# A change to a kernel

A Trainium2 kernel in raw Bass. Each change is traced through the code before it is run; then its result is given, and at the end why.

## The inputs

The reference program's inputs, by name, type and shape:

~~~text
x: float32 [32, 128, 2048]
itok_B_1_7: int32 [32]
itok_B_1_14: int32 [32]
L0_cond_weight: float32 [2048, 2048]
L0_cond_bias: float32 [2048]
L0_cond_lora_a_weights: float32 [8, 16, 2048]
L0_cond_lora_b_weights: float32 [8, 2048, 16]
L0_cond_scaling_factors: float32 [8]
L1_cond_weight: float32 [16, 2048, 2048]
~~~

## The kernel

This version passes the check below. Parts that the changes do not touch are left out, as marked.

~~~python
from contextlib import ExitStack
import concourse.bass as bass
from concourse import mybir
F32 = mybir.dt.float32
F32R = mybir.dt.float32r
I32 = mybir.dt.int32
ALU = mybir.AluOpType
P = 128
NB = 32
T = 16
HT = 8
G = 4
NG = 4
NQ = 8
NA = 8
RANK = 16
NW = 16
C1 = 4
NU = 8
K = 7
LORA_K = (2, 3, 5, 6)
NRAW = 8
NWS = 4
NOST = 4
LB0 = 3
MM = 0.2267
LEAD = 8.0
SAVE_AFTER = 5
def plan_blocks():
    blocks = []
    held = []
    for g in range(NG):
        for k in range(K):
            if k in (2, 5):
                blocks.append(("LA", g, 1 if k == 2 else 3))
            late = []
            for o in range(HT):
                blocks.append(("W", g, k, o))
                if held:
                    blocks += held
                    held = []
                if k == 6:
                    late.append(("LB", g, k, o))
                    if o:
                        blocks.append(late.pop(0))
            if k in (0, 4):
                blocks.append(("LA", g, 0 if k == 0 else 2))
            held += late
        for h in range(2):
            for kc in range(C1):
                for u in range(NU):
                    for j in range(3):
                        blocks.append(("S", g, h, kc, u, j))
                        if held:
                            blocks += held
                            held = []
    return blocks
COST = {"W": 24 * MM, "LA": 16 * MM, "LB": 0.24}
LORA_COST = 0.24
def raws_of(kind, index):
# ... lines 61 to 68 left out
                [("w0", o + HT, 0), ("w0", o, 0)],
                [("scratch", 1, o), ("w0", o, 1)],
                [("w0", o + HT, 0), ("w0", o + HT, 1)]][k]
    if kind == "X":
        g, k, b = index
        b11, b21, b12, b22 = (("x", g, h, b, i) for h in range(2) for i in range(2))
        return [[b11],
# ... lines 76 to 91 left out
def saved(kind, index):
    return (kind == "W" and index[0] == 0 and index[1] in (1, 4, 5, 6)) or (kind == "X" and index[1] == 1)
def pool_steps(kind, index):
    if kind == "W":
        g, k, o = index
        steps = []
        if g == 0:
            steps = {1: ["sub"], 4: ["sub"], 5: ["sub"], 6: ["add"]}.get(k, [])
        if k in (0, 3) or (g == 0 and k in (4, 6)):
            steps = steps + ["eye"]
        return steps
    if kind == "X":
        return {1: ["sub", "add"], 3: ["sub"], 4: ["sub"], 6: ["sub"]}.get(index[1], [])
    if kind == "LA":
        return {2: ["neg"], 3: ["add"]}.get(index[1], [])
    if kind == "S":
        g, h, kc, u, j = index
        return ["eye2"] if u // 2 == kc else []
    return []
def program(nc, xt, a0, w0, w1, bt, bias, row, col, seq, half, scal, eye, out):
    blocks = plan_blocks()
    at = {b: n for n, b in enumerate(blocks)}
    ts, te, now = [], [], 0.0
# ... lines 115 to 120 left out
    slot_of = {b: n for n, b in enumerate(slots)}
    def slot_done(n):
        b = slots[n]
        return at[b[:5] + (2,)] if b[0] == "S" and b[5] == 1 else at[b]
    def half_of(g, k):
        return (g + k) % 2
    def unit_of(g, s):
        return (HT * ((g + 1) % 2) if s < HT else HT * (g % 2)) + s % HT
    def half_done(g, k):
        if k >= 2:
            return at["LA", g, (k - 2) // 2] if k in (2, 6) else at["W", g, k - 2, HT - 1]
        if g == 0:
            return None
        return at["S", g - 1, 1, C1 - 1, 3 if k == 0 else NU - 1, 2]
    def y_done(g, h, u):
        if h == 1:
            return at["S", g, 0, C1 - 1, u, 2]
        return at["W", g, 6 if u >= 4 else 5, HT - 1]
    splits = []
# ... lines 140 to 142 left out
    for g in range(NG):
        for k in range(K):
            n = half_done(g, k)
            need = ts[at["LA", g, 1 if k == 2 else 3] if k in (2, 5) else at["W", g, k, 0]]
            free = te[n] if n is not None else -42.0 + 42.0 * k
            for b in range(G):
                key = free + 0.3 + (need - free) * (b + 0.2) / 4.6
                splits.append((key, need, "X", (g, k, b)))
        for h in range(2):
            for u in range(NU):
# ... lines 153 to 163 left out
                splits.append((need - 16.0 + q, need, "BS", (g, i, q)))
    splits.sort()
    number = {(kind, *index): n for n, (_, _, kind, index) in enumerate(splits)}
    place, prior, landed, raws = [], [], [], {}
    owner = [None] * NRAW
    fills = [0] * NRAW
    saves, save_count = {}, [0] * NRAW
    pool_no, pool_total = {}, 0
    for n, (_, _, kind, index) in enumerate(splits):
        raws[n] = []
        for what in raws_of(kind, index):
# ... lines 175 to 185 left out
        for step, what in enumerate(pool_steps(kind, index)):
# ... lines 187 to 190 left out
        for i, (r, what) in enumerate(raws[n]):
# ... lines 192 to 194 left out
    for g in range(NG):
        for k in range(1, K):
            for o in range(HT):
                for part in range(2 if k in (4, 6) else 1):
                    count += 1
                    ev_no[g, k, o, part] = count
    def out_no(g, h, kc, b):
        return ((g * 2 + h) * C1 + kc) * G + b
    with ExitStack() as ctx:
        def sb(name, shape, dt=F32):
            return ctx.enter_context(nc.sbuf_tensor(name, shape, dt))
        def sem(name):
            return ctx.enter_context(nc.semaphore(name))
        ops = sb("ops", [P, 2 * HT, 2, 512], F32R)
        cb = sb("cb", [P, 4, HT, 512])
        ws = sb("ws", [P, NWS, 2, 1024], F32R)
        raw = sb("raw", [P, NRAW, 1024])
        bs = sb("bs", [P, 2, 2, 1024], F32R)
        lows = sb("lows", [P, G * P], F32R)
        ost = sb("ost", [P, NOST, 512])
        eye_s = sb("eye_s", [P, P])
        bias_s = sb("bias_s", [P, T])
        sorted_f = sb("sorted_f", [P, 3, NB])
        order_i = sb("order_i", [1, 5, NB], I32)
        mask = sb("mask", [P, NB])
        part_s = sb("part_s", [P, NB])
        half_s = sb("half_s", [P, NB])
        scal_s = sb("scal_s", [P, NA])
        first = cb[:, 3].rearrange("p o n -> p (o n)")
        wide = first[0:NB, 0:3 * P].rearrange("p (k n) -> p k n", k=3)
        table = first[0:NB, 384:387]
        row_f, same = first[0:NB, 400:432], first[0:NB, 432:464]
        earlier, key = first[0:NB, 464:496], first[0:NB, 496:528]
        odd, base = first[0:NB, 528:560], first[0:NB, 560:592]
        put, ones = first[0:NB, 592:624], first[0:NB, 624:656]
        key_col, rank = first[0:NB, 656:657], first[0:NB, 658:659]
        odd_i = first[0:NB, 660:692].bitcast(I32)
        row_i, col_i = first[0:NB, 704:736].bitcast(I32), first[0:NB, 736:738].bitcast(I32)
        seq_s = first[0:NB, 768:768 + 4 * NB]
        places, index_row, below, diag = (seq_s[:, NB * i:NB * i + NB] for i in range(4))
        index_col = first[0:NB, 900:901]
        bank = [ctx.enter_context(nc.psum_tensor(f"acc{i}", [P, 512], F32)) for i in range(8)]
        acca = bank[7]
        s_const = sem("s_const")
        s_eye = sem("s_eye")
        s_ids = sem("s_ids")
        s_ones = sem("s_ones")
        s_key = sem("s_key")
        s_count = sem("s_count")
        s_put = sem("s_put")
        s_order = sem("s_order")
        s_mask = sem("s_mask")
        s_raw = [sem(f"s_raw{i}") for i in range(NRAW)]
        s_save = [sem(f"s_save{i}") for i in range(NRAW)]
        s_pool = sem("s_pool")
        s_dadd = sem("s_dadd")
        s_hi = sem("s_hi")
        s_lo = sem("s_lo")
# ... lines 253 to 258 left out
        w0_sums = nc.dram_tensor("w0_sums", (4, HT, P, 1024), F32).ap()
        x_sums = nc.dram_tensor("x_sums", (NG, G, P, 1024), F32).ap()
        sum_of = {1: 0, 4: 1, 5: 2, 6: 3}
        def raw_tile(n, i):
            kind, index = splits[n][2:4]
            t = raw[:, place[raws[n][i][0]], :]
            if kind == "BS":
                return t[0:2 * RANK]
            return t[:, 0:512] if kind == "LA" else t
        def cube(g, h, u):
            return cb[:, 2 * h + u // 4, 2 * u % HT:2 * u % HT + 2, :]
        def bank_of(b):
            if b[0] in ("W", "LB"):
                _, g, k, o = b
                return bank[o % 4] if k == 6 else bank[4 + (HT * k + o) % 3]
            return None
        def l1_bank(h, kc, b):
            return bank[(0 if (h * C1 + kc) % 2 else 4) + b]
        scalar_tasks, vector_tasks, stores = [], [], []
        for n, (key_, _, kind, index) in enumerate(splits):
            scalar_tasks.append((key_, n, "hi", index))
            vector_tasks.append((key_ + 1.2, n, "lo", index))
            if n in dadd_no:
                vector_tasks.append((key_ - 0.5, n, "dadd", index))
        vector_tasks.append((10.0, 0, "mask", None))
        for g in range(NG):
            for i in range(2):
                vector_tasks.append((te[at["LA", g, 2 * i + 1]] + 0.2, 2 * g + i, "low", None))
# ... lines 287 to 300 left out
        scalar_tasks.sort(key=lambda t: t[:2])
        vector_tasks.sort(key=lambda t: t[:2])
        stores.sort()
        def load_order(eng, what, q):
            top = (NB, NW, NA, 2)[what]
            lo, hi = (G * q, G * q + G) if what < 3 else (2 * q + 1, 2 * q + 2)
            _, values = nc.values_load_multi_w_load_instructions(
                order_i[0:1, what, lo:hi], engines=[eng.engine], min_val=0, max_val=top - 1)
            return values
        def load_flags(eng, what, top):
            _, values = nc.values_load_multi_w_load_instructions(
                order_i[0:1, what, 0:T], engines=[eng.engine], min_val=0, max_val=top)
            return values
        block = ctx.enter_context(nc.Block())
        @block.sync
        def _(eng):
            registers = {}
            def order(q, what):
                if (what, q) not in registers:
                    registers.pop((what, q - 4 if what == 0 else q - 2), None)
                    registers[what, q] = load_order(eng, what, q)
                return registers[what, q]
            eng.dma_start(row_i, row).then_inc(s_ids, 16)
            eng.dma_start(col_i, col).then_inc(s_ids, 16)
            eng.dma_start(first[0:NB, 768:768 + 4 * NB + 5], seq).then_inc(s_ids, 16)
            eng.dma_start(eye_s[:], eye).then_inc(s_eye, 16)
            def store(i, where):
                g, h, kc, b = where
                batch = order(2 * g + h, 0)[b]
                eng.wait_ge(s_ev1, i + 1)
                eng.dma_start(out[bass.ds(batch, 1), :, kc * 512:(kc + 1) * 512].rearrange("a p n -> (a p) n"),
                              ost[:, i % NOST, :]).then_inc(s_out[i % NOST], 16)
            def save(n):
                kind, index = splits[n][2:4]
                r, _ = saves[n]
                if n in dadd_no:
                    eng.wait_ge(s_dadd, dadd_no[n])
                else:
                    eng.wait_ge(s_pool, pool_no[n, len(pool_steps(kind, index)) - 1])
                dst = w0_sums[sum_of[index[1]], index[2]] if kind == "W" else x_sums[index[0], index[2]]
                eng.dma_start(dst, raw[:, place[r], :]).then_inc(s_save[place[r]], 16)
            stored, waiting, ordered = 0, [], False
            for r in range(len(place)):
                n, i, what = split_of[r]
                while waiting and raws[waiting[0]][-1][0] + SAVE_AFTER <= r:
                    save(waiting.pop(0))
                if prior[r] is not None:
                    m, j, _ = split_of[prior[r]]
                    while stored < len(stores) and stores[stored][0] <= splits[m][0]:
                        store(*stores[stored][1:])
                        stored += 1
                    kind, index = splits[m][2:4]
                    if j + 1 < len(raws[m]):
                        if m in dadd_no and j == 1:
                            eng.wait_ge(s_dadd, dadd_no[m])
                        else:
                            eng.wait_ge(s_pool, pool_no[m, j])
                    else:
                        eng.wait_ge(s_lo, m + 1)
                        if m in saves:
                            eng.wait_ge(s_save[place[r]], saves[m][1])
                if what[0] not in ("w0", "scratch", "t2") and not ordered:
                    ordered = True
                    eng.wait_ge(s_order, 4)
                dst, done = raw[:, place[r], :], s_raw[place[r]]
                if what[0] == "w0":
                    eng.dma_start(dst, w0[what[1], what[2]]).then_inc(done, 16)
                elif what[0] == "scratch":
                    eng.dma_start(dst, w0_sums[sum_of[what[1]], what[2]]).then_inc(done, 16)
                elif what[0] == "t2":
                    eng.dma_start(dst, x_sums[what[1], what[2]]).then_inc(done, 16)
                elif what[0] == "x":
                    _, g, h, b, ih = what
                    src = xt[bass.ds(order(2 * g + h, 0)[b], 1), ih].rearrange("a p n -> (a p) n")
                    eng.dma_start(dst, src).then_inc(done, 16)
                elif what[0] == "a0":
                    _, g, h, ih = what
                    for b in range(G):
                        src = a0[bass.ds(order(2 * g + h, 2)[b], 1), ih].rearrange("a p n -> (a p) n")
                        eng.dma_start(dst[:, P * b:P * b + P], src).then_inc(done, 16)
                elif what[0] == "bt":
                    _, g, k, q = what
                    h, oh = k // 2, k % 2
                    for b in range(2):
                        src = bt[bass.ds(order(2 * g + h, 2)[2 * q + b], 1), :, oh * 1024:(oh + 1) * 1024]
                        eng.dma_start(dst[RANK * b:RANK * (b + 1)], src.rearrange("a r n -> (a r) n"))\
                            .then_inc(done, 16)
                else:
                    _, g, h, kc, u, j = what
                    q = 2 * g + h
                    src = w1[bass.ds(order(q, 1)[j + (j > 0)], 1), kc, u].rearrange("a p n -> (a p) n")
                    cond = {"cond": order(q, 3)[0], "cond_hint": False} if j == 2 else {}
                    eng.dma_start(dst, src, **cond).then_inc(done, 16)
                if r == 3:
                    eng.dma_start(half_s[:], half).then_inc(s_const, 16)
                    eng.dma_start(scal_s[:], scal).then_inc(s_const, 16)
                    eng.dma_start(bias_s[:], bias).then_inc(s_const, 16)
                if n in saves and i + 1 == len(raws[n]):
                    waiting.append(n)
            for i in range(stored, len(stores)):
                store(*stores[i][1:])
            for k in range(NOST):
                eng.wait_ge(s_out[k], 16 * (NB * C1 // NOST))
        @block.gpsimd
        def _(eng):
            eng.memset(ones, 1.0).then_inc(s_ones, 1)
            eng.wait_ge(s_eye, 16)
            for n, (_, _, kind, index) in enumerate(splits):
                steps = pool_steps(kind, index)
                for i, step in enumerate(steps):
                    if step in ("sub", "add"):
                        for j in range(2):
                            if not (i and j == 0):
                                r = raws[n][i + j][0]
                                eng.wait_ge(s_raw[place[r]], landed[r])
                        if i:
                            eng.wait_ge(s_pool, pool_no[n, i - 1])
                        a, b = raw_tile(n, i), raw_tile(n, i + 1)
                        eng.tensor_tensor(b, b, a, ALU.subtract if step == "sub" else ALU.add).then_inc(s_pool, 1)
                        continue
                    r = raws[n][-1][0]
                    t = raw_tile(n, len(raws[n]) - 1)
                    if i:
                        eng.wait_ge(s_pool, pool_no[n, i - 1])
                    else:
                        eng.wait_ge(s_raw[place[r]], landed[r])
                    if step == "eye":
                        v = t[:, P * index[2]:P * index[2] + P]
                        eng.tensor_tensor(v, v, eye_s[:], ALU.add).then_inc(s_pool, 1)
                    elif step == "neg":
                        eng.tensor_scalar(t, t, -1.0, None, ALU.mult).then_inc(s_pool, 1)
                    else:
                        c = 2 * index[3] % 4
                        for s2 in range(2):
                            v = t[:, 512 * s2 + P * (c + s2):512 * s2 + P * (c + s2) + P]
                            ins = eng.tensor_tensor(v, v, eye_s[:], ALU.add)
                        ins.then_inc(s_pool, 1)
        def a_view(n):
            return ws[:, n % NWS, 0, :].rearrange("p (t n) -> p t n", t=HT)
        def split_views(n):
# ... lines 441 to 447 left out
                k = unit_of(g, 2 * u)
                v, hi, lo = cube(g, h, u), ops[:, k:k + 2, 0, :], ops[:, k:k + 2, 1, :]
                return [(v, hi)], [(v, hi, lo)]
            t = raw_tile(n, len(raws[n]) - 1)
            if kind == "X":
                g, k, b = index
                i = HT * half_of(g, k)
# ... lines 455 to 465 left out
        def _(eng):
            for _, n, what, index in scalar_tasks:
                if what == "ev1":
                    g, h, kc, b = index
                    if n >= NOST:
                        eng.wait_ge(s_out[n % NOST], 16 * (n // NOST))
                    eng.wait_ge(s_mm, at["S", g, h, kc, NU - 1, max(0, b - 1)] + 1)
                    eng.copy(ost[:, n % NOST, :], l1_bank(h, kc, b)[:]).then_inc(s_ev1, 1)
                    continue
                if what == "ev0":
                    g, k, o, _ = index
                    if g:
                        eng.wait_ge(s_lo, number["Y", g - 1, 0, o // 2] + 1)
                    else:
                        eng.wait_ge(s_order, 4)
                    eng.wait_ge(s_mm, at["W", g, k, o] + 1)
                    eng.copy(cb[:, 0, o, :], bank_of(("W", g, k, o))[:]).then_inc(s_v, 1)
                    continue
                kind = splits[n][2]
                if n in dadd_no:
                    eng.wait_ge(s_dadd, dadd_no[n])
                elif pool_steps(kind, index):
                    eng.wait_ge(s_pool, pool_no[n, len(pool_steps(kind, index)) - 1])
                elif raws[n]:
                    r = raws[n][-1][0]
                    eng.wait_ge(s_raw[place[r]], landed[r])
                if kind in ("W", "LA", "S"):
                    m = slot_of[(kind,) + index]
                    if m >= NWS:
                        eng.wait_ge(s_mm, slot_done(m - NWS) + 1)
                elif kind == "X":
                    m = half_done(*index[:2])
                    if m is not None:
                        eng.wait_ge(s_mm, m + 1)
                elif kind == "Y":
                    g, h, u = index
                    eng.wait_ge(s_mm, y_done(g, h, u) + 1)
                    final = ((g, 2, 2 * u + 1, 0), (g, 4, 2 * u - HT + 1, 1),
                             (g, 6, 2 * u + 1, 0), (g, 6, 2 * u - HT + 1, 1))[2 * h + u // 4]
                    eng.wait_ge(s_ev0, ev_no[final])
                elif kind == "BS":
                    g, i, q = index
                    if i >= 2:
                        eng.wait_ge(s_mm, at["W", g, LORA_K[i - 2], HT - 1] + 1)
                    elif g:
                        eng.wait_ge(s_mm, at["LB" if i else "W", g - 1, LORA_K[i + 2], HT - 1] + 1)
                for src, hi in split_views(n)[0]:
                    ins = eng.copy(hi, src)
                ins.then_inc(s_hi, 1)
        @block.vector
        def _(eng):
            eng.wait_ge(s_ids, 48)
            eng.tensor_copy(row_f, row_i).then_inc(s_key, 1)
            eng.tensor_copy(table[:, 1:3], col_i).then_inc(s_key, 1)
            eng.tensor_copy(table[:, 0:1], index_col).then_inc(s_key, 1)
            eng.wait_ge(s_key, 3)
            eng.tensor_scalar(same, row_f, table[:, 1:2], None, ALU.is_equal).then_inc(s_key, 1)
            eng.scalar_tensor_tensor(out=base, in0=row_f, scalar=float(NB), in1=index_row,
                                     op0=ALU.mult, op1=ALU.add).then_inc(s_key, 1)
            eng.tensor_copy(wide, table.unsqueeze(2).to_broadcast([NB, 3, P])).then_inc(s_key, 1)
            eng.wait_ge(s_key, 4)
            eng.tensor_tensor(earlier, same, below, ALU.mult).then_inc(s_key, 1)
            eng.wait_ge(s_count, 1)
            counted = acca[0:NB, 0:2 * NB]
            eng.tensor_copy(odd_i, counted[:, NB:2 * NB]).then_inc(s_key, 1)
            eng.wait_ge(s_key, 8)
            eng.tensor_scalar(odd_i, odd_i, 1, None, ALU.bitwise_and).then_inc(s_key, 1)
            eng.tensor_copy(key, counted[:, NB:2 * NB]).then_inc(s_key, 1)
            eng.wait_ge(s_key, 10)
            eng.tensor_tensor(key, key, odd_i, ALU.subtract).then_inc(s_key, 1)
            eng.wait_ge(s_key, 11)
            eng.tensor_tensor(key, counted[:, 0:NB], key, ALU.subtract).then_inc(s_key, 1)
            eng.wait_ge(s_key, 12)
            eng.tensor_scalar(key, key, 1.5, -2048.0, ALU.is_gt, ALU.mult).then_inc(s_key, 1)
            eng.wait_ge(s_key, 13)
            eng.tensor_tensor(key, key, base, ALU.add).then_inc(s_key, 1)
            eng.wait_ge(s_key, 14)
            eng.tensor_tensor(odd, key, diag, ALU.mult).then_inc(s_key, 1)
            eng.wait_ge(s_key, 15)
            eng.tensor_reduce(key_col, odd, mybir.AxisListType.X, ALU.add).then_inc(s_key, 1)
            eng.wait_ge(s_key, 16)
            eng.tensor_scalar(same, key, key_col[:, 0:1], None, ALU.is_lt).then_inc(s_key, 1)
            eng.wait_ge(s_key, 17)
            eng.tensor_reduce(rank, same, mybir.AxisListType.X, ALU.add).then_inc(s_key, 1)
            eng.wait_ge(s_key, 18)
            eng.tensor_scalar(put, places, rank[:, 0:1], None, ALU.is_equal).then_inc(s_key, 1)
            eng.wait_ge(s_put, 1)
            eng.tensor_copy(sorted_f[:].rearrange("p k b -> p (k b)"), acca[:, 0:3 * NB]).then_inc(s_order, 1)
            eng.wait_ge(s_order, 1)
            eng.tensor_copy(order_i[:, 0:3, :], sorted_f[0:1]).then_inc(s_order, 1)
            pairs = sorted_f[0:1, 1, :].rearrange("p (q two) -> p q two", two=2)
            eng.tensor_tensor(order_i[:, 3, 0:T], pairs[:, :, 0], pairs[:, :, 1], ALU.not_equal)\
                .then_inc(s_order, 1)
            eng.wait_ge(s_order, 3)
            eng.tensor_scalar(order_i[:, 4, 0:T], order_i[:, 3, 0:T], -3.0, 3.0, ALU.mult, ALU.add)\
                .then_inc(s_order, 1)
            idsb_f = sorted_f[:, 2, :]
            for _, n, what, index in vector_tasks:
                if what == "mask":
                    eng.wait_ge(s_const, 48)
                    eng.tensor_scalar(mask[:], idsb_f, 0.0, scal_s[:, 0:1], ALU.is_equal, ALU.mult)\
                        .then_inc(s_mask, 1)
                    for a in range(1, NA):
                        eng.tensor_scalar(part_s[:], idsb_f, float(a), scal_s[:, a:a + 1], ALU.is_equal,
                                          ALU.mult).then_inc(s_mask, 1)
                        eng.wait_ge(s_mask, 2 * a)
                        eng.tensor_tensor(mask[:], mask[:], part_s[:], ALU.add).then_inc(s_mask, 1)
                        eng.wait_ge(s_mask, 2 * a + 1)
                    eng.tensor_tensor(mask[:], mask[:], half_s[:], ALU.mult).then_inc(s_mask, 1)
                    eng.wait_ge(s_mask, 2 * NA)
                    continue
                if what == "dadd":
                    eng.wait_ge(s_pool, pool_no[n, 0])
                    r = raws[n][2][0]
                    eng.wait_ge(s_raw[place[r]], landed[r])
                    a, b = raw_tile(n, 1), raw_tile(n, 2)
                    eng.tensor_tensor(b, b, a, ALU.add).then_inc(s_dadd, 1)
# ... lines 583 to 605 left out
                if what == "ev0":
# ... lines 607 to 640 left out
                    else:
                        ins = eng.scalar_tensor_tensor(out=c22, in0=acc, scalar=hi_bias, in1=c22,
                                                       op0=ALU.add, op1=ALU.add)
                    ins.then_inc(s_ev0, 1)
                    continue
                eng.wait_ge(s_hi, n + 1)
                for src, hi, lo in split_views(n)[1]:
                    ins = eng.tensor_tensor(lo, src, hi, ALU.subtract) if hi is not None else eng.tensor_copy(lo, src)
                ins.then_inc(s_lo, 1)
        @block.tensor
        def _(eng):
            eng.wait_ge(s_ones, 1)
            eng.wait_ge(s_key, 7)
            eng.matmul(acca[0:NB, 0:NB], ones, same, start=True, stop=True)
            eng.matmul(acca[0:NB, NB:2 * NB], ones, earlier, start=True, stop=True).then_inc(s_count, 1)
            eng.wait_ge(s_key, 19)
            for k in range(3):
                ins = eng.matmul(acca[:, NB * k:NB * (k + 1)], wide[:, k, :], put, start=True, stop=True)
            ins.then_inc(s_put, 1)
            eng.wait_ge(s_order, 4)
            differ, turned = load_flags(eng, 3, 1), load_flags(eng, 4, 3)
            for blk in blocks:
                if blk[0] == "LA":
                    _, g, i = blk
                    k = (0, 2, 4, 5)[i]
                    n, h = slot_of[blk], HT * half_of(g, k)
                    eng.wait_ge(s_lo, number[blk] + 1)
                    if i % 2:
                        eng.wait_ge(s_lo, max(number["X", g, k, b] for b in range(G)) + 1)
                    elif i == 0 and g:
                        eng.wait_ge(s_ev1, out_no(g - 1, 1, 2, 3) + 1)
                    elif i == 2:
                        eng.wait_ge(s_low, 4 * g + 2)
                    for t in range(HT):
                        for w in range(2):
                            ins = eng.matmul(acca[:], a_view(n)[:, t, :], ops[:, h + t, w, :],
                                             start=(i % 2 == 0 and t == 0 and w == 0),
                                             stop=(i % 2 == 1 and t == HT - 1 and w == 1))
                    ins.then_inc(s_mm, 1)
                elif blk[0] == "W":
                    _, g, k, o = blk
                    n, h, acc = slot_of[blk] % NWS, HT * half_of(g, k), bank_of(blk)[:]
                    if o == 0 and k not in (2, 5):
                        eng.wait_ge(s_lo, max(number["X", g, k, b] for b in range(G)) + 1)
                    eng.wait_ge(s_lo, number[blk] + 1)
                    if k == 6:
                        if o >= 4:
# ... lines 688 to 699 left out
                    for t in range(HT):
                        wh, wl = ws[:, n, 0, P * t:P * t + P], ws[:, n, 1, P * t:P * t + P]
                        xh, xl = ops[:, h + t, 0, :], ops[:, h + t, 1, :]
                        eng.matmul(acc, wh, xh, start=(t == 0), stop=False)
                        eng.matmul(acc, wh, xl, start=False, stop=False)
                        if t == HT - 1 and k in (2, 3, 5):
                            i = LORA_K.index(k)
                            if o == 0:
                                eng.wait_ge(s_lo, max(number["BS", g, i, q] for q in range(2)) + 1)
                                eng.wait_ge(s_low, 4 * g + 2 * (i // 2) + 2)
                            for q in range(2):
# ... lines 711 to 713 left out
                        ins = eng.matmul(acc, wl, xh, start=False, stop=(t == HT - 1))
                    ins.then_inc(s_mm, 1)
                elif blk[0] == "LB":
                    _, g, k, o = blk
                    acc = bank_of(blk)[:]
                    if o == 0:
                        eng.wait_ge(s_lo, max(number["BS", g, 3, q] for q in range(2)) + 1)
                    eng.wait_ge(s_ev0, ev_no[g, 6, o, 0])
                    for q in range(2):
# ... lines 723 to 726 left out
                else:
# ... lines 728 to 743 left out
                    for s2 in range(2):
# ... lines 745 to 752 left out
                        for b in ((0, 1), (2,), (3,))[j]:
# ... lines 754 to 758 left out
                            ins = eng.matmul(acc, yl, wh, start=False, stop=end)
                    ins.then_inc(s_mm, 1)
def kernel(x, itok_B_1_7, itok_B_1_14, L0_cond_weight, L0_cond_bias, L0_cond_lora_a_weights,
           L0_cond_lora_b_weights, L0_cond_scaling_factors, L1_cond_weight):
# ... lines 763 to 765 left out
    c = np.ascontiguousarray
    x = np.asarray(x)
    at = np.arange(NB)
    quad, lane = at // G, at % G
    places = np.where(lane < 2, 2 * quad + lane, NB // 2 + 2 * quad + lane - 2)
    arrays = {
        "xt": c(x.reshape(NB, P, 2, HT, P).transpose(0, 2, 4, 3, 1)).reshape(NB, 2, P, HT * P),
# ... lines 773 to 776 left out
        .reshape(NW, C1, NU, P, 1024),
        "bt": c(np.asarray(L0_cond_lora_b_weights).transpose(0, 2, 1)),
        "bias": c(np.asarray(L0_cond_bias).reshape(T, P).T),
        "row": c(np.broadcast_to(np.asarray(itok_B_1_14).reshape(1, NB), (NB, NB))),
        "col": c(np.stack([np.asarray(itok_B_1_14), np.asarray(itok_B_1_7)], axis=1)),
        "seq": c(np.hstack([np.tile(places, (NB, 1)), np.tile(at, (NB, 1)), at[:, None] < at[None, :],
                            np.eye(NB), np.tile(at[:, None], (1, 5))]).astype(np.float32)),
        "half": c((np.arange(P)[:, None] % 32 // RANK == np.arange(NB)[None, :] % 2).astype(np.float32)),
        "scal": c(np.broadcast_to(np.asarray(L0_cond_scaling_factors).reshape(1, NA), (P, NA))),
        "eye": np.eye(P, dtype=np.float32),
    }
    nc = bacc.Bacc("TRN2", target_bir_lowering=False, num_devices=1, dynamic_dma_scratch_size=1024)
    aps = {name: nc.dram_tensor(name, a.shape, mybir.dt.from_np(a.dtype), kind="ExternalInput").ap()
           for name, a in arrays.items()}
    o = nc.dram_tensor("out", (NB, P, T * P), F32, kind="ExternalOutput").ap()
# ... lines 792 to 795 left out
~~~

## The check

Each version is built for the chip and then run in the instruction-level simulator with its race detector on. The run must end, and the outputs must be finite and agree with the reference within bounds. A version can fail by a data race, a semaphore race, a deadlock, NaN or inf, wrong values, a read of memory that it has not written, or a refusal by the build. The simulator fills memory that was never written with NaN and refuses most reads of bytes that still belong to an earlier tile. The race detector takes semaphore waits and drains, with what follows from them, as order. Queue order serves between TensorE's matmuls and transposes, except in the row-tile case below; on another engine it does not order a compute instruction's write after an earlier compute instruction's read, whatever the distance. It also counts as data races, when nothing orders them, two engines on one PSUM bank and 32-partition quadrant, reads included; two matmuls from different row tiles of one tiling mode into one bank and quadrant; and two Pool instructions in which different Q7 cores both read or both write the same 16 partitions, the cores being counted from each operand's start partition. A wait on an engine's compute instruction covers its earlier compute instructions. Most reads of SBUF or PSUM bytes last written under another tensor's name are refused, padding included.

## Change 1, to the kernel above

~~~diff
--- before.py
+++ after.py
@@ -23,6 +23,9 @@
 NWS = 4
 NOST = 4
 LB0 = 3
+IDS = 5 * NB + 3
+STEP = 2048.0
+WARM = 11
 MM = 0.2267
 LEAD = 8.0
 SAVE_AFTER = 5
@@ -69,6 +72,8 @@
                 [("w0", o + HT, 0), ("w0", o, 0)],
                 [("scratch", 1, o), ("w0", o, 1)],
                 [("w0", o + HT, 0), ("w0", o + HT, 1)]][k]
+    if kind == "XH":
+        return [("x", 0, 0, index[1], 0)] if index[0] == 0 else []
     if kind == "X":
         g, k, b = index
         b11, b21, b12, b22 = (("x", g, h, b, i) for h in range(2) for i in range(2))
@@ -108,7 +113,7 @@
         g, h, kc, u, j = index
         return ["eye2"] if u // 2 == kc else []
     return []
-def program(nc, xt, a0, w0, w1, bt, bias, row, col, seq, half, scal, eye, out):
+def program(nc, xt, a0, w0, w1, bt, bias, ids, half, scal, eye, out):
     blocks = plan_blocks()
     at = {b: n for n, b in enumerate(blocks)}
     ts, te, now = [], [], 0.0
@@ -146,6 +151,9 @@
             need = ts[at["LA", g, 1 if k == 2 else 3] if k in (2, 5) else at["W", g, k, 0]]
             free = te[n] if n is not None else -42.0 + 42.0 * k
             for b in range(G):
+                if g == k == 0:
+                    splits += [(-42.0 + b, need, "XH", (0, b)), (-38.0 + b, need, "XH", (1, b))]
+                    continue
                 key = free + 0.3 + (need - free) * (b + 0.2) / 4.6
                 splits.append((key, need, "X", (g, k, b)))
         for h in range(2):
@@ -164,6 +172,10 @@
                 splits.append((need - 16.0 + q, need, "BS", (g, i, q)))
     splits.sort()
     number = {(kind, *index): n for n, (_, _, kind, index) in enumerate(splits)}
+    def x_split(g, k, part=1):
+        if g == k == 0:
+            return max(number["XH", part, b] for b in range(G))
+        return max(number["X", g, k, b] for b in range(G))
     place, prior, landed, raws = [], [], [], {}
     owner = [None] * NRAW
     fills = [0] * NRAW
@@ -214,25 +226,25 @@
         ost = sb("ost", [P, NOST, 512])
         eye_s = sb("eye_s", [P, P])
         bias_s = sb("bias_s", [P, T])
-        sorted_f = sb("sorted_f", [P, 3, NB])
+        sorted_f = sb("sorted_f", [P, NB])
         order_i = sb("order_i", [1, 5, NB], I32)
         mask = sb("mask", [P, NB])
         part_s = sb("part_s", [P, NB])
         half_s = sb("half_s", [P, NB])
         scal_s = sb("scal_s", [P, NA])
         first = cb[:, 3].rearrange("p o n -> p (o n)")
-        wide = first[0:NB, 0:3 * P].rearrange("p (k n) -> p k n", k=3)
-        table = first[0:NB, 384:387]
-        row_f, same = first[0:NB, 400:432], first[0:NB, 432:464]
-        earlier, key = first[0:NB, 464:496], first[0:NB, 496:528]
-        odd, base = first[0:NB, 528:560], first[0:NB, 560:592]
-        put, ones = first[0:NB, 592:624], first[0:NB, 624:656]
-        key_col, rank = first[0:NB, 656:657], first[0:NB, 658:659]
-        odd_i = first[0:NB, 660:692].bitcast(I32)
-        row_i, col_i = first[0:NB, 704:736].bitcast(I32), first[0:NB, 736:738].bitcast(I32)
-        seq_s = first[0:NB, 768:768 + 4 * NB]
-        places, index_row, below, diag = (seq_s[:, NB * i:NB * i + NB] for i in range(4))
-        index_col = first[0:NB, 900:901]
+        wide = first[0:NB, 0:P]
+        ids_i = first[0:NB, 128:128 + IDS].bitcast(I32)
+        ids_f = first[0:NB, 384:384 + IDS]
+        row_f, index_row = ids_f[:, 0:NB + 1], ids_f[:, NB + 1:2 * NB + 2]
+        index_col, id14_col = ids_f[:, 2 * NB + 1:2 * NB + 2], ids_f[:, NB:NB + 1]
+        id7_col = ids_f[:, 2 * NB + 2:2 * NB + 3]
+        sides = ids_f[:, 2 * NB + 3:4 * NB + 3].rearrange("p (s n) -> p s n", s=2)
+        places = ids_f[:, 4 * NB + 3:5 * NB + 3]
+        near = first[0:NB, 640:704].rearrange("p (s n) -> p s n", s=2)
+        base, pair, key = (first[0:NB, c:c + NB + 1] for c in (704, 740, 776))
+        below, put, ones = (first[0:NB, c:c + NB] for c in (812, 844, 876))
+        rank, odd_i = first[0:NB, 908:909], first[0:NB, 912:912 + NB + 1].bitcast(I32)
         bank = [ctx.enter_context(nc.psum_tensor(f"acc{i}", [P, 512], F32)) for i in range(8)]
         acca = bank[7]
         s_const = sem("s_const")
@@ -244,6 +256,7 @@
         s_put = sem("s_put")
         s_order = sem("s_order")
         s_mask = sem("s_mask")
+        s_first = [sem(f"s_first{b}") for b in range(G)]
         s_raw = [sem(f"s_raw{i}") for i in range(NRAW)]
         s_save = [sem(f"s_save{i}") for i in range(NRAW)]
         s_pool = sem("s_pool")
@@ -280,7 +293,7 @@
             vector_tasks.append((key_ + 1.2, n, "lo", index))
             if n in dadd_no:
                 vector_tasks.append((key_ - 0.5, n, "dadd", index))
-        vector_tasks.append((10.0, 0, "mask", None))
+        vector_tasks.append((20.0, 0, "mask", None))
         for g in range(NG):
             for i in range(2):
                 vector_tasks.append((te[at["LA", g, 2 * i + 1]] + 0.2, 2 * g + i, "low", None))
@@ -301,9 +314,9 @@
         scalar_tasks.sort(key=lambda t: t[:2])
         vector_tasks.sort(key=lambda t: t[:2])
         stores.sort()
-        def load_order(eng, what, q):
+        def load_order(eng, what, q, first=0, last=G):
             top = (NB, NW, NA, 2)[what]
-            lo, hi = (G * q, G * q + G) if what < 3 else (2 * q + 1, 2 * q + 2)
+            lo, hi = (G * q + first, G * q + last) if what < 3 else (2 * q + 1, 2 * q + 2)
             _, values = nc.values_load_multi_w_load_instructions(
                 order_i[0:1, what, lo:hi], engines=[eng.engine], min_val=0, max_val=top - 1)
             return values
@@ -320,9 +333,7 @@
                     registers.pop((what, q - 4 if what == 0 else q - 2), None)
                     registers[what, q] = load_order(eng, what, q)
                 return registers[what, q]
-            eng.dma_start(row_i, row).then_inc(s_ids, 16)
-            eng.dma_start(col_i, col).then_inc(s_ids, 16)
-            eng.dma_start(first[0:NB, 768:768 + 4 * NB + 5], seq).then_inc(s_ids, 16)
+            eng.dma_start(ids_i, ids).then_inc(s_ids, 16)
             eng.dma_start(eye_s[:], eye).then_inc(s_eye, 16)
             def store(i, where):
                 g, h, kc, b = where
@@ -339,7 +350,7 @@
                     eng.wait_ge(s_pool, pool_no[n, len(pool_steps(kind, index)) - 1])
                 dst = w0_sums[sum_of[index[1]], index[2]] if kind == "W" else x_sums[index[0], index[2]]
                 eng.dma_start(dst, raw[:, place[r], :]).then_inc(s_save[place[r]], 16)
-            stored, waiting, ordered = 0, [], False
+            stored, waiting, ordered, batches = 0, [], False, []
             for r in range(len(place)):
                 n, i, what = split_of[r]
                 while waiting and raws[waiting[0]][-1][0] + SAVE_AFTER <= r:
@@ -350,6 +361,8 @@
                         store(*stores[stored][1:])
                         stored += 1
                     kind, index = splits[m][2:4]
+                    if kind == "XH":
+                        m = number["XH", 1, index[1]]
                     if j + 1 < len(raws[m]):
                         if m in dadd_no and j == 1:
                             eng.wait_ge(s_dadd, dadd_no[m])
@@ -361,7 +374,7 @@
                             eng.wait_ge(s_save[place[r]], saves[m][1])
                 if what[0] not in ("w0", "scratch", "t2") and not ordered:
                     ordered = True
-                    eng.wait_ge(s_order, 4)
+                    eng.wait_ge(s_order, 1)
                 dst, done = raw[:, place[r], :], s_raw[place[r]]
                 if what[0] == "w0":
                     eng.dma_start(dst, w0[what[1], what[2]]).then_inc(done, 16)
@@ -369,6 +382,17 @@
                     eng.dma_start(dst, w0_sums[sum_of[what[1]], what[2]]).then_inc(done, 16)
                 elif what[0] == "t2":
                     eng.dma_start(dst, x_sums[what[1], what[2]]).then_inc(done, 16)
+                elif what[0] == "x" and splits[n][2] == "XH":
+                    b = what[3]
+                    batches.append(load_order(eng, 0, 0, b, b + 1)[0])
+                    src = xt[bass.ds(batches[b], 1), 0].rearrange("a p n -> (a p) n")
+                    eng.dma_start(dst[:, 0:512], src[:, 0:512]).then_inc(done, 16)
+                    if b == G - 1:
+                        for c in range(G):
+                            src = xt[bass.ds(batches[c], 1), 0].rearrange("a p n -> (a p) n")
+                            late = raw[:, place[raws[number["XH", 0, c]][0][0]], 512:1024]
+                            eng.dma_start(late, src[:, 512:1024]).then_inc(s_first[c], 16)
+                        registers[0, 0] = batches
                 elif what[0] == "x":
                     _, g, h, b, ih = what
                     src = xt[bass.ds(order(2 * g + h, 0)[b], 1), ih].rearrange("a p n -> (a p) n")
@@ -391,7 +415,7 @@
                     src = w1[bass.ds(order(q, 1)[j + (j > 0)], 1), kc, u].rearrange("a p n -> (a p) n")
                     cond = {"cond": order(q, 3)[0], "cond_hint": False} if j == 2 else {}
                     eng.dma_start(dst, src, **cond).then_inc(done, 16)
-                if r == 3:
+                if r == 14:
                     eng.dma_start(half_s[:], half).then_inc(s_const, 16)
                     eng.dma_start(scal_s[:], scal).then_inc(s_const, 16)
                     eng.dma_start(bias_s[:], bias).then_inc(s_const, 16)
@@ -448,6 +472,13 @@
                 k = unit_of(g, 2 * u)
                 v, hi, lo = cube(g, h, u), ops[:, k:k + 2, 0, :], ops[:, k:k + 2, 1, :]
                 return [(v, hi)], [(v, hi, lo)]
+            if kind == "XH":
+                part, b = index
+                t = raw_tile(number["XH", 0, b], 0)[:, 512 * part:512 * part + 512]
+                i = 4 * part
+                v = t.rearrange("p (t n) -> p t n", t=4)
+                hi, lo = (ops[:, i:i + 4, w, P * b:P * b + P] for w in range(2))
+                return [(v, hi)], [(v, hi, lo)]
             t = raw_tile(n, len(raws[n]) - 1)
             if kind == "X":
                 g, k, b = index
@@ -476,8 +507,6 @@
                     g, k, o, _ = index
                     if g:
                         eng.wait_ge(s_lo, number["Y", g - 1, 0, o // 2] + 1)
-                    else:
-                        eng.wait_ge(s_order, 4)
                     eng.wait_ge(s_mm, at["W", g, k, o] + 1)
                     eng.copy(cb[:, 0, o, :], bank_of(("W", g, k, o))[:]).then_inc(s_v, 1)
                     continue
@@ -489,6 +518,8 @@
                 elif raws[n]:
                     r = raws[n][-1][0]
                     eng.wait_ge(s_raw[place[r]], landed[r])
+                elif kind == "XH":
+                    eng.wait_ge(s_first[index[1]], 16)
                 if kind in ("W", "LA", "S"):
                     m = slot_of[(kind,) + index]
                     if m >= NWS:
@@ -514,52 +545,45 @@
                 ins.then_inc(s_hi, 1)
         @block.vector
         def _(eng):
-            eng.wait_ge(s_ids, 48)
-            eng.tensor_copy(row_f, row_i).then_inc(s_key, 1)
-            eng.tensor_copy(table[:, 1:3], col_i).then_inc(s_key, 1)
-            eng.tensor_copy(table[:, 0:1], index_col).then_inc(s_key, 1)
-            eng.wait_ge(s_key, 3)
-            eng.tensor_scalar(same, row_f, table[:, 1:2], None, ALU.is_equal).then_inc(s_key, 1)
+            eng.wait_ge(s_ids, 16)
+            eng.tensor_copy(ids_f, ids_i).then_inc(s_key, 1)
+            eng.wait_ge(s_key, 1)
+            eng.scalar_tensor_tensor(out=near, in0=row_f[:, 0:NB].unsqueeze(1).to_broadcast([NB, 2, NB]),
+                                     scalar=id14_col, in1=sides, op0=ALU.is_equal, op1=ALU.mult).then_inc(s_key, 1)
             eng.scalar_tensor_tensor(out=base, in0=row_f, scalar=float(NB), in1=index_row,
                                      op0=ALU.mult, op1=ALU.add).then_inc(s_key, 1)
-            eng.tensor_copy(wide, table.unsqueeze(2).to_broadcast([NB, 3, P])).then_inc(s_key, 1)
+            eng.wait_ge(s_count, 1)
+            before, after = (acca[0:NB, c:c + NB + 1] for c in (0, NB + 1))
+            eng.tensor_copy(odd_i, before).then_inc(s_key, 1)
             eng.wait_ge(s_key, 4)
-            eng.tensor_tensor(earlier, same, below, ALU.mult).then_inc(s_key, 1)
-            eng.wait_ge(s_count, 1)
-            counted = acca[0:NB, 0:2 * NB]
-            eng.tensor_copy(odd_i, counted[:, NB:2 * NB]).then_inc(s_key, 1)
+            eng.tensor_scalar(odd_i, odd_i, 1, None, ALU.bitwise_and).then_inc(s_key, 1)
+            eng.wait_ge(s_key, 5)
+            eng.scalar_tensor_tensor(out=pair, in0=odd_i, scalar=STEP, in1=after,
+                                     op0=ALU.mult, op1=ALU.add).then_inc(s_key, 1)
+            eng.wait_ge(s_key, 6)
+            eng.scalar_tensor_tensor(out=key, in0=pair, scalar=STEP, in1=base,
+                                     op0=ALU.min, op1=ALU.subtract).then_inc(s_key, 1)
+            eng.wait_ge(s_key, 7)
+            eng.tensor_scalar(below, key[:, 0:NB], key[:, NB:NB + 1], None, ALU.is_gt).then_inc(s_key, 1)
             eng.wait_ge(s_key, 8)
-            eng.tensor_scalar(odd_i, odd_i, 1, None, ALU.bitwise_and).then_inc(s_key, 1)
-            eng.tensor_copy(key, counted[:, NB:2 * NB]).then_inc(s_key, 1)
-            eng.wait_ge(s_key, 10)
-            eng.tensor_tensor(key, key, odd_i, ALU.subtract).then_inc(s_key, 1)
-            eng.wait_ge(s_key, 11)
-            eng.tensor_tensor(key, counted[:, 0:NB], key, ALU.subtract).then_inc(s_key, 1)
-            eng.wait_ge(s_key, 12)
-            eng.tensor_scalar(key, key, 1.5, -2048.0, ALU.is_gt, ALU.mult).then_inc(s_key, 1)
-            eng.wait_ge(s_key, 13)
-            eng.tensor_tensor(key, key, base, ALU.add).then_inc(s_key, 1)
-            eng.wait_ge(s_key, 14)
-            eng.tensor_tensor(odd, key, diag, ALU.mult).then_inc(s_key, 1)
-            eng.wait_ge(s_key, 15)
-            eng.tensor_reduce(key_col, odd, mybir.AxisListType.X, ALU.add).then_inc(s_key, 1)
-            eng.wait_ge(s_key, 16)
-            eng.tensor_scalar(same, key, key_col[:, 0:1], None, ALU.is_lt).then_inc(s_key, 1)
-            eng.wait_ge(s_key, 17)
-            eng.tensor_reduce(rank, same, mybir.AxisListType.X, ALU.add).then_inc(s_key, 1)
-            eng.wait_ge(s_key, 18)
+            eng.tensor_reduce(rank, below, mybir.AxisListType.X, ALU.add).then_inc(s_key, 1)
+            eng.wait_ge(s_key, 9)
             eng.tensor_scalar(put, places, rank[:, 0:1], None, ALU.is_equal).then_inc(s_key, 1)
+            eng.tensor_copy(wide, id7_col.to_broadcast([NB, P])).then_inc(s_key, 1)
             eng.wait_ge(s_put, 1)
-            eng.tensor_copy(sorted_f[:].rearrange("p k b -> p (k b)"), acca[:, 0:3 * NB]).then_inc(s_order, 1)
-            eng.wait_ge(s_order, 1)
-            eng.tensor_copy(order_i[:, 0:3, :], sorted_f[0:1]).then_inc(s_order, 1)
-            pairs = sorted_f[0:1, 1, :].rearrange("p (q two) -> p q two", two=2)
+            eng.tensor_copy(order_i[:, 0:2, :].rearrange("p k b -> p (k b)"), acca[0:1, 128:128 + 2 * NB])\
+                .then_inc(s_order, 1)
+            eng.wait_ge(s_put, 2)
+            eng.tensor_copy(sorted_f[:], bank[6][:, 0:NB]).then_inc(s_order, 1)
+            eng.wait_ge(s_order, 2)
+            eng.tensor_copy(order_i[:, 2, :], sorted_f[0:1]).then_inc(s_order, 1)
+            pairs = order_i[:, 1, :].rearrange("p (q two) -> p q two", two=2)
             eng.tensor_tensor(order_i[:, 3, 0:T], pairs[:, :, 0], pairs[:, :, 1], ALU.not_equal)\
                 .then_inc(s_order, 1)
-            eng.wait_ge(s_order, 3)
+            eng.wait_ge(s_order, 4)
             eng.tensor_scalar(order_i[:, 4, 0:T], order_i[:, 3, 0:T], -3.0, 3.0, ALU.mult, ALU.add)\
                 .then_inc(s_order, 1)
-            idsb_f = sorted_f[:, 2, :]
+            idsb_f = sorted_f[:]
             for _, n, what, index in vector_tasks:
                 if what == "mask":
                     eng.wait_ge(s_const, 48)
@@ -650,14 +674,21 @@
         @block.tensor
         def _(eng):
             eng.wait_ge(s_ones, 1)
-            eng.wait_ge(s_key, 7)
-            eng.matmul(acca[0:NB, 0:NB], ones, same, start=True, stop=True)
-            eng.matmul(acca[0:NB, NB:2 * NB], ones, earlier, start=True, stop=True).then_inc(s_count, 1)
-            eng.wait_ge(s_key, 19)
-            for k in range(3):
-                ins = eng.matmul(acca[:, NB * k:NB * (k + 1)], wide[:, k, :], put, start=True, stop=True)
-            ins.then_inc(s_put, 1)
-            eng.wait_ge(s_order, 4)
+            eng.wait_ge(s_key, 2)
+            for side in range(2):
+                c = (NB + 1) * side
+                eng.matmul(acca[0:NB, c:c + NB], ones, near[:, side, :], start=True, stop=True)
+                ins = eng.matmul(acca[0:NB, c + NB:c + NB + 1], near[:, side, :], ones[:, 0:1], start=True, stop=True)
+            ins.then_inc(s_count, 1)
+            eng.wait_ge(s_key, 10)
+            eng.matmul(acca[0:1, 128:128 + NB], index_col, put, start=True, stop=True)
+            eng.matmul(acca[0:1, 128 + NB:128 + 2 * NB], id14_col, put, start=True, stop=True).then_inc(s_put, 1)
+            eng.wait_ge(s_key, 11)
+            eng.matmul(bank[6][:, 0:NB], wide, put, start=True, stop=True).then_inc(s_put, 1)
+            eng.wait_ge(s_hi, 1)
+            for i in range(WARM):
+                eng.matmul(bank[0][:], ws[:, 0, 0, 0:P], ws[:, 0, 0, 0:512], start=True, stop=True)
+            eng.wait_ge(s_order, 5)
             differ, turned = load_flags(eng, 3, 1), load_flags(eng, 4, 3)
             for blk in blocks:
                 if blk[0] == "LA":
@@ -666,7 +697,7 @@
                     n, h = slot_of[blk], HT * half_of(g, k)
                     eng.wait_ge(s_lo, number[blk] + 1)
                     if i % 2:
-                        eng.wait_ge(s_lo, max(number["X", g, k, b] for b in range(G)) + 1)
+                        eng.wait_ge(s_lo, x_split(g, k) + 1)
                     elif i == 0 and g:
                         eng.wait_ge(s_ev1, out_no(g - 1, 1, 2, 3) + 1)
                     elif i == 2:
@@ -681,7 +712,7 @@
                     _, g, k, o = blk
                     n, h, acc = slot_of[blk] % NWS, HT * half_of(g, k), bank_of(blk)[:]
                     if o == 0 and k not in (2, 5):
-                        eng.wait_ge(s_lo, max(number["X", g, k, b] for b in range(G)) + 1)
+                        eng.wait_ge(s_lo, x_split(g, k, 0) + 1)
                     eng.wait_ge(s_lo, number[blk] + 1)
                     if k == 6:
                         if o >= 4:
@@ -700,6 +731,8 @@
                     for t in range(HT):
                         wh, wl = ws[:, n, 0, P * t:P * t + P], ws[:, n, 1, P * t:P * t + P]
                         xh, xl = ops[:, h + t, 0, :], ops[:, h + t, 1, :]
+                        if g == k == o == 0 and t == 4:
+                            eng.wait_ge(s_lo, x_split(g, k) + 1)
                         eng.matmul(acc, wh, xh, start=(t == 0), stop=False)
                         eng.matmul(acc, wh, xl, start=False, stop=False)
                         if t == HT - 1 and k in (2, 3, 5):
@@ -766,7 +799,7 @@
     c = np.ascontiguousarray
     x = np.asarray(x)
     at = np.arange(NB)
-    quad, lane = at // G, at % G
+    quad, lane, id14 = at // G, at % G, np.asarray(itok_B_1_14)
     places = np.where(lane < 2, 2 * quad + lane, NB // 2 + 2 * quad + lane - 2)
     arrays = {
         "xt": c(x.reshape(NB, P, 2, HT, P).transpose(0, 2, 4, 3, 1)).reshape(NB, 2, P, HT * P),
@@ -777,10 +810,9 @@
         .reshape(NW, C1, NU, P, 1024),
         "bt": c(np.asarray(L0_cond_lora_b_weights).transpose(0, 2, 1)),
         "bias": c(np.asarray(L0_cond_bias).reshape(T, P).T),
-        "row": c(np.broadcast_to(np.asarray(itok_B_1_14).reshape(1, NB), (NB, NB))),
-        "col": c(np.stack([np.asarray(itok_B_1_14), np.asarray(itok_B_1_7)], axis=1)),
-        "seq": c(np.hstack([np.tile(places, (NB, 1)), np.tile(at, (NB, 1)), at[:, None] < at[None, :],
-                            np.eye(NB), np.tile(at[:, None], (1, 5))]).astype(np.float32)),
+        "ids": c(np.hstack([np.tile(id14, (NB, 1)), id14[:, None], np.tile(at, (NB, 1)), at[:, None],
+                            np.asarray(itok_B_1_7)[:, None], at[:, None] < at, STEP * (at[:, None] > at),
+                            np.tile(places, (NB, 1))]).astype(np.int32)),
         "half": c((np.arange(P)[:, None] % 32 // RANK == np.arange(NB)[None, :] % 2).astype(np.float32)),
         "scal": c(np.broadcast_to(np.asarray(L0_cond_scaling_factors).reshape(1, NA), (P, NA))),
         "eye": np.eye(P, dtype=np.float32),
~~~

### Trace

1. Hunks in order.
- Constants `IDS` = 163, `STEP`, `WARM`.
- `raws_of`: kind "XH", one raw for part 0, none for part 1. `program` takes `ids`.
- Splits for g = k = 0: keys −42..−39 (part 0), −38..−35 (part 1); `x_split`.
- `sorted_f` shrinks to [P, 32]; `first` (`cb[:, 3]`) gets a new layout; semaphores `s_first[0..3]`.
- Mask key 10 → 20; `load_order` takes a sub-range.
- Sync: one `ids` DMA; XH redirect of `m`; `s_order` wait 4 → 1; half-tile loads; constants at r == 14.
- `split_views` for XH. Scalar: the `s_order` wait in "ev0" goes, an `s_first` wait comes.
- Vector prologue rewritten (`s_key`, `s_order`, banks 7 and 6).
- Tensor prologue rewritten, warm matmuls into bank 0, `x_split` waits. Host array `ids`.

2. Layout. Host columns: 32+1+32+1+1+32+32+32 = 163 = `IDS`. In `ids_f`: `row_f` 0:33, `id14_col` 32, `index_row` 33:66, `index_col` 65, `id7_col` 66, `sides` 67:131, `places` 131:163, matching the host order. In `first`: `wide` 0:128, `ids_i` 128:291, `ids_f` 384:547, `near` 640:704, `base` 704:737, `pair` 740:773, `key` 776:809, `below` 812:844, `put` 844:876, `ones` 876:908, `rank` 908, `odd_i` 912:945. The ranges are disjoint and all belong to `cb`.

3. `s_key` counts: `ids_f` 1, `near` 2, `base` 3, `odd_i` 4, and-mask 5, `pair` 6, `key` 7, `below` 8, `rank` 9, `put` 10, `wide` 11. Each reader waits for its writer: 1, 4, 5, 6 (covers `base`), 7, 8, 9. TensorE waits 2 for `near`, 10 for `put`, 11 for `wide`, and `s_ones` for `ones`. `s_ids` has one DMA and a wait of 16.

4. Is the ranking the same? `near[p,0,n]` = same id and p < n; `near[p,1,n]` = 2048 where same id and p > n. `ones` × `near` gives the column sums on all 32 partitions; `near` as stationary against `ones[:, 0:1]` puts the sum for m on partition m, in column 32 or 65. So `before` (0:33) counts earlier equals and `after` (33:66) is 2048 × later equals. min(`pair`, 2048) is 2048 when the earlier count is odd or a later equal exists. The old test, count − (earlier − odd) > 1.5, holds always for odd and for even exactly when a later equal exists. `base` is at most 15·32+31 = 511. The new `key` is the negated old one and `is_gt` replaces `is_lt`, so `rank` is unchanged.

5. Operands and banks. `pair` takes one PSUM input, `after`. All prologue matmuls before the warm ones have K = 32 from partition 0, one row tile, each with `start=True`; the Trainium skill, "PSUM — Partial Sum Buffer", states that this clears bits and keeps the data of unwritten columns readable. Bank 7: VectorE reads end at `s_key` 6, TensorE writes columns 128:192 after 10, VectorE reads them after `s_put` 1, while TensorE moves to bank 6. Bank 6 is read after `s_put` 2; its next writer, W(0,0,2) at 4 + 2 % 3 = 6, follows `wait_ge(s_order, 5)`. On a one-column fp32 output at an odd column the Trainium skill gives only element alignment, which columns 33 and 65 meet.

6. `s_order`: rows 0:2 → 1, `sorted_f` → 2, row 2 → 3, row 3 → 4, row 4 → 5. `pairs` reads row 1 behind `wait_ge(s_order, 2)`; row 4 waits 4; TensorE's flags wait 5. Consistent.

7. Sync waits only for `s_order` 1: can it read row 2 ("a0", "bt") or row 3 too early? With `NRAW` = 8, slots are reused from about r = 8, and a last raw's reuse runs `eng.wait_ge(s_lo, m + 1)`. Every `s_lo` increment follows the whole VectorE prologue, and a wait covers earlier instructions. LA(0,0) is needed after eight W blocks, about 8 × 5.44 = 43. Ahead of it lie four XH raws, the W(0,0,o) raws and X(0,1,b) (keys about 2, 13, 23, 33, several raws each). An `s_lo` wait falls before the first "a0" load. The LA keys themselves are in lines left out.

8. XH loads. Trips b = 0..3 load 0:512 on `s_raw`, one DMA of 16 each. At b = 3 four DMAs fill 512:1024, each on its own `s_first[c]`. Part 0 copies read 0:512 only, disjoint from the late write. Part 1 has empty `raws`, so `wait_ge(s_first[...], 16)` applies. Reuse of such a slot: `m` becomes part 1, `j + 1 < 0` is false, and the wait is `s_lo` ≥ m+1, which follows `s_first` → `s_hi` → `s_lo`. That wait needs trip b = 3 already issued; the four keys are the range −42..−39, and the slot choice is in lines left out. `registers[0, 0] = batches` holds four values of row 0, as `order(0, 0)[b]` expects.

9. Consumers of `ops`. `half_of(0,0)` = 0; part 0 fills t = 0..3, part 1 t = 4..7. W(0,0,0) waits `x_split(0,0,0)+1`, then `x_split(0,0)+1` before t = 4. W(0,0,1..7) and LA(0,0) come later on TensorE's own stream, behind both waits.

10. Removed wait in "ev0", g = 0. `wait_ge(s_mm, at["W", ...] + 1)` remains, and TensorE passes `s_order` 5 before any block. The prologue is thus ordered before later writes to `cb`.

11. Constants at r == 14, mask at key 20. Raws up to 14 wait on splits with keys well below 20, so the mask's `s_const` 48 is reachable. The VectorE "ev0" tasks start at k = 1, past time 47, hence their reads of `bias_s` come behind the mask's wait.

12. Warm matmuls read `ws[:, 0, 0, 0:512]` after `s_hi` ≥ 1. Who writes it? The hi copy of W(0,0,0), slot 0. The wait covers it only if that split sorts before key −42; the W keys are in lines 140 to 142, left out. The printed sync code lets "w0" loads go ahead of the `s_order` wait, which fits W leading, without proving it. The later rewrite of slot 0 waits `s_mm` ≥ `slot_done(0)+1`, covering the warm reads. Bank 0 is next written by W(0,6,0) with `start=(t == 0)`, and its readers wait on `s_mm`.

13. Weighing. No printed line yields a fault: counts, layout, ranking and bank hand-overs close. The riskiest new access is the warm read of `ws` slot 0, closed by `eng.wait_ge(s_hi, 1)` provided W(0,0,0) is split 0; next is sync's read of row 2, closed by `eng.wait_ge(s_lo, m + 1)`. A refusal of the one-column matmul is a lesser possibility. The version is expected to pass.

Verdict before the run: it passes the check (chance of passing: 70 in 100).

### Result

The version passed the check. It also gave the right result on a Trainium2 chip.

## Why change 1 passed

A near version failed with a data race:

~~~text
PsumBankConflict: PSUM bank conflict (core 0): DVE READ(acc7) and the earlier PE WRITE(acc7) both use PSUM bank 7, partitions 0-31, and nothing orders them: the earlier instruction is PE instruction #7 and engine DVE is only synchronized with PE instructions through #6.
Prior Instruction I-18489 :  PE Matmult wait:S[s_key]>=11 out=[dt.float32@acc7_set+192:[[512, 128], [1, 32]]] in=[dt.float32@cb_set+13132:[[16384, 32], [1, 32]], dt.float32@cb_set+12288:[[16384, 32], [1, 128]]] start_tensor_calc=True stop_tensor_calc=True tile_size=(32, 128) tile_position=(0, 0)  update:S[s_put]++1
[cut]
~~~

From that version to this one:

~~~diff
--- before.py
+++ after.py
@@ -575,5 +575,5 @@
                 .then_inc(s_order, 1)
             eng.wait_ge(s_put, 2)
-            eng.tensor_copy(sorted_f[:], acca[:, 192:192 + NB]).then_inc(s_order, 1)
+            eng.tensor_copy(sorted_f[:], bank[6][:, 0:NB]).then_inc(s_order, 1)
             eng.wait_ge(s_order, 2)
             eng.tensor_copy(order_i[:, 2, :], sorted_f[0:1]).then_inc(s_order, 1)
@@ -685,5 +685,5 @@
             eng.matmul(acca[0:1, 128 + NB:128 + 2 * NB], id14_col, put, start=True, stop=True).then_inc(s_put, 1)
             eng.wait_ge(s_key, 11)
-            eng.matmul(acca[:, 192:192 + NB], wide, put, start=True, stop=True).then_inc(s_put, 1)
+            eng.matmul(bank[6][:, 0:NB], wide, put, start=True, stop=True).then_inc(s_put, 1)
             eng.wait_ge(s_hi, 1)
             for i in range(WARM):
~~~

The tightest place was the hand-over of PSUM bank 7 between TensorE and VectorE. The `id14_col` matmul raises `s_put` to 1, and VectorE then copies `acca[0:1, 128:128 + 2 * NB]` into `order_i`. TensorE's next matmul, `wide` × `put`, waits only on `s_key` 11, which VectorE raises before that copy, so nothing orders the two. The line `eng.matmul(bank[6][:, 0:NB], wide, put, ...)` keeps them in different banks. Bank 6 is read behind `eng.wait_ge(s_put, 2)` and rewritten only after `eng.wait_ge(s_order, 5)`.

The near version sent that matmul to `acca[:, 192:192 + NB]`. It is I-18489, PE instruction #7, after four counting matmuls and two `put` matmuls. The reading instruction is cut from the message. It is likely the `order_i` copy, since `s_put` 1 covers TensorE through #6 only, while the `sorted_f` copy waits for 2.

Columns 128:192 and 192:224 are disjoint, yet the message counts by bank and partitions 0-31. The Trainium skill, "PSUM — Partial Sum Buffer", agrees: two engines on one bank and quadrant collide even at different columns. The kernel before the change kept all three matmuls in bank 7, protected by a single `s_put` increment on the last one. The near version on a chip: not run.

The trace in hindsight. The forecast was right. Step 5 decided it, noting that VectorE reads bank 7 after `s_put` 1 "while TensorE moves to bank 6", though step 13 did not rank this among the risks. One slip stands in step 5: "one-column fp32 output ... columns 33 and 65". The one-column outputs lie at `c + NB`, columns 32 and 65; column 33 starts a 32-column output. Steps 7, 8, 11 and 12 rested on left-out lines (LA and W keys, slot choice, the `bias_s` read). The result settles those doubts: the warm read of `ws` and sync's reads of `order_i` rows 2 and 3 were ordered, and the one-column matmul was built.

To carry over. When one semaphore increment after a group of matmuls is split so that a reader starts early, check that every matmul still to come writes another PSUM bank or quadrant than the one being read, or is ordered against the read; disjoint columns are not enough.
